# A change to a kernel

A Trainium2 kernel in Tile for eight cores. Each change is traced through the code before it is run; then its result is given, and at the end why.

## The inputs

From the reference program:

~~~python
kernel_name = 'mk_adaln_ffn_d1_seqx_r4_6d815f'
~~~

The reference program's inputs, by name, type and shape, before any split over the cores:

~~~text
x: bfloat16 [64, 64, 256]
cond_512: bfloat16 [64, 128]
L0_cond_down_project: bfloat16 [256, 64]
L0_cond_down_gamma: bfloat16 [128, 64]
L0_cond_down_beta: bfloat16 [128, 64]
L0_cond_up_project: bfloat16 [64, 256]
L0_cond_up_gamma: bfloat16 [128, 256]
L0_cond_up_beta: bfloat16 [128, 256]
L0_ffn_attn_norm_w: bfloat16 [256]
L0_ffn_ffn_norm_w: bfloat16 [256]
L0_ffn_qkv_w: bfloat16 [256, 1536]
L0_ffn_qkv_b: bfloat16 [1536]
L0_ffn_proj_w: bfloat16 [1024, 256]
L0_ffn_proj_b: bfloat16 [256]
L0_ffn_attn_sink: bfloat16 [16]
L0_ffn_gate_w: bfloat16 [256, 32]
L0_ffn_gate_b: bfloat16 [32]
L0_ffn_W_up: bfloat16 [32, 256, 512]
L0_ffn_W_down: bfloat16 [32, 256, 256]
~~~

## The kernel

This version passes the check below.

~~~python
import numpy as np
import concourse.bass as bass
from concourse import mybir
from concourse.libnrt import PhysicalAddress, get_dma_mask_from_physical, logical_to_physical_core_id
BF = mybir.dt.bfloat16
F16 = mybir.dt.float16
F32 = mybir.dt.float32
AF = mybir.ActivationFunctionType
ALU = mybir.AluOpType
AX = mybir.AxisListType
def input_shard_spec():
    ax = ("core_a", "core_b", "hbm")
    return {"x": (ax, None, None), "cond_512": (ax, None)}
def const_tables():
    pos = np.arange(64, dtype=np.float32) / 32.0
    inv = (1.0 / 150000.0 ** (np.arange(0, 64, 2, dtype=np.float32) / 64.0)).astype(np.float32)
    f = inv[:, None] * pos[None, :]
    cos = np.repeat(np.cos(f), 2, axis=0)
    sin = np.repeat(np.sin(f), 2, axis=0)
    cos = np.concatenate([cos, cos], 0)
    sin = np.concatenate([sin, sin], 0)
    rope = np.stack([cos, sin, cos / 8, sin / 8, sin / 8, -cos / 8], 1)
    ident = np.eye(128, dtype=np.float32)
    q = np.arange(128) % 64
    mask = np.where(np.arange(64)[None, :] > q[:, None], -1e30, 0.0).astype(np.float32)
    tri = (np.arange(128)[:, None] < np.arange(32)[None, :]).astype(np.float32)
    ev = np.arange(128, dtype=np.float32)[:, None]
    iota = np.broadcast_to(np.arange(128, dtype=np.float32)[None, :], (128, 128))
    return np.concatenate([ident, rope.reshape(128, 384), mask, tri, ev, iota], 1).astype(np.float32)
def bc(ap, axis, n):
    a = ap.unsqueeze(axis)
    shp = list(a.shape)
    shp[axis] = n
    return a.to_broadcast(shp)
def kernel(tc, ins, outs):
    nc = tc.nc
    E = 32
    x, cond = ins["x"], ins["cond_512"]
    L = {k[3:]: v for k, v in ins.items() if k.startswith("L0_")}
    import contextlib
    with contextlib.ExitStack() as st:
        wp = st.enter_context(tc.sbuf_pool(name="wp", bufs=1))
        bp = st.enter_context(tc.sbuf_pool(name="bp", bufs=1))
        sp = st.enter_context(tc.sbuf_pool(name="sp", bufs=2))
        pp = st.enter_context(tc.psum_pool(name="pp", bufs=3))
        cur = [0]
        nc.scalar.preload_act_table_set("natural_log_exp_and_others") if hasattr(nc.scalar, "preload_act_table_set") else nc.preload_act_table_set("natural_log_exp_and_others")
        def bank(dt=F32, shape=(128, 512), g=None):
            return pp.tile(list(shape), dt, name=f"bk{cur[0] if g is None else g}")
        def W(shape, dt, name):
            return wp.tile(list(shape), dt, name=name)
        ya = pp.tile([128, 4, 256], F32, name="ya", bufs=1)
        ones = W([128, 128], BF, "ones")
        nc.vector.memset(ones[:], 1.0)
        for _ in range(7):
            nc.tensor.matmul(ya[:, 0:2, :].rearrange("p i n -> p (i n)"), ones[:], bc(ones[:], 1, 4), start=True, stop=True, skip_group_check=True)
        x_sb = bp.tile([128, 4, 256], BF, name="x_sb")
        cond_sb = W([8, 128], BF, "cond_sb")
        ctab = W([128, 128], F32, "ctab")
        ctr = bp.tile([128, 609], F32, name="big")
        dgb = W([128, 2, 64], BF, "dgb")
        ugb = W([128, 2, 256], BF, "ugb")
        pd = W([128, 2, 64], BF, "pd")
        pu = W([128, 256], BF, "pu")
        wq = W([128, 2, 512], BF, "wq")
        wqs = bp.tile([128, 4096], BF, name="yT")
        wqv = wqs[:, 0:2048].rearrange("p (k n) -> p k n", k=2)
        qbv = W([1, 256], BF, "qbv")
        wo = W([128, 8, 256], BF, "wo")
        wg = W([128, 2, 32], BF, "wg")
        gb = W([1, 32], BF, "gb")
        wup = W([128, E, 2, 512], BF, "wup")
        wdn = W([128, E, 2, 256], BF, "wdn")
        tabs = nc.inline_tensor(const_tables(), name="ctabs")
        qkvb = L["ffn_qkv_b"]
        vr = W([24, 64], BF, "vr")
        nr = W([6, 128], BF, "nr")
        srow = W([1, 16], BF, "srow")
        nc.sync.dma_start(out=x_sb[:], in_=x[:, :, :].flatten().rearrange("(i p d) -> p i d", p=128, d=256))
        nc.scalar.dma_start(out=cond_sb[:], in_=cond[:, :])
        nc.sync.dma_start(out=ctab[:, 0:128], in_=tabs[:, 0:128])
        nc.sync.dma_start(out=ctr[:], in_=tabs[:, 128:737])
        nc.scalar.dma_start(out=dgb[:, 0, :], in_=L["cond_down_gamma"][:, :])
        nc.scalar.dma_start(out=dgb[:, 1, :], in_=L["cond_down_beta"][:, :])
        nc.scalar.dma_start(out=pd[:], in_=L["cond_down_project"][:, :].rearrange("(k p) h -> p k h", p=128))
        nc.sync.dma_start(out=ugb[:, 0, :], in_=L["cond_up_gamma"][:, :])
        nc.sync.dma_start(out=ugb[:, 1, :], in_=L["cond_up_beta"][:, :])
        nc.sync.dma_start(out=pu[0:64, :], in_=L["cond_up_project"][:, :])
        nc.sync.dma_start(out=pu[64:128, :], in_=L["cond_up_project"][:, :])
        nc.sync.dma_start(out=wqv, in_=L["ffn_qkv_w"][:, 0:1024].rearrange("(k p) n -> p k n", p=128))
        nc.sync.dma_start(out=wq[:], in_=L["ffn_qkv_w"][:, 1024:1536].rearrange("(k p) n -> p k n", p=128))
        nc.gpsimd.dma_start(out=nr[0:2, :], in_=L["ffn_attn_norm_w"][:].rearrange("(k p) -> k p", p=128))
        nc.gpsimd.dma_start(out=nr[2:4, :], in_=L["ffn_ffn_norm_w"][:].rearrange("(k p) -> k p", p=128))
        nc.gpsimd.dma_start(out=nr[4:6, :], in_=L["ffn_proj_b"][:].rearrange("(k p) -> k p", p=128))
        nc.gpsimd.dma_start(out=vr[:], in_=qkvb[:].rearrange("(r d) -> r d", d=64))
        nc.gpsimd.dma_start(out=srow[:], in_=L["ffn_attn_sink"][:].unsqueeze(0))
        nc.gpsimd.dma_start(out=qbv[:], in_=qkvb[1280:1536].unsqueeze(0))
        nc.gpsimd.dma_start(out=gb[:], in_=L["ffn_gate_b"][:].unsqueeze(0))
        wov = L["ffn_proj_w"][:, :].rearrange("(g h r d) n -> h d g r n", g=2, h=2, r=4)
        for hh in range(2):
            for g in range(2):
                nc.sync.dma_start(out=wo[hh * 64:hh * 64 + 64, g * 4:g * 4 + 4, :], in_=wov[hh][:, g])
        nc.sync.dma_start(out=wg[:], in_=L["ffn_gate_w"][:, :].rearrange("(k p) n -> p k n", p=128))
        for e in range(0, E, 4):
            nc.sync.dma_start(out=wup[:, e:e + 4].rearrange("p e k n -> p (e k) n"),
                              in_=L["ffn_W_up"][e:e + 4].rearrange("e (k p) n -> p (e k) n", p=128))
            nc.sync.dma_start(out=wdn[:, e:e + 4].rearrange("p e k n -> p (e k) n"),
                              in_=L["ffn_W_down"][e:e + 4].rearrange("e (k p) n -> p (e k) n", p=128))
        idb = W([128, 128], BF, "idb")
        idh = W([128, 128], F16, "idh")
        rope = W([128, 6, 64], F16, "rope")
        maskt = W([128, 64], BF, "maskt")
        nc.vector.tensor_copy(idb[:], ctab[:, 0:128])
        nc.gpsimd.tensor_copy(idh[:], ctab[:, 0:128])
        nc.gpsimd.tensor_copy(rope[:].rearrange("p a b -> p (a b)"), ctr[:, 0:384])
        nc.gpsimd.tensor_copy(maskt[:], ctr[:, 384:448])
        S0, S1, S2, N1, ST = 20, 17, 13, 76, 4
        SS = S1 + S2
        trib = W([32, 32], BF, "trib")
        nc.gpsimd.tensor_copy(trib[:], ctr[0:32, 448:480])
        iop = W([32, N1], F32, "iop")
        nc.gpsimd.tensor_scalar(iop[:], ctr[0:32, 481:481 + N1], 1.0, None, op0=ALU.add)
        evb = W([32, 1], BF, "evb")
        nc.gpsimd.tensor_copy(evb[:], ctr[0:32, 480:481])
        tvb = W([32, 4], BF, "tvb")
        for i in range(4):
            nc.gpsimd.memset(tvb[:, i:i + 1], float(i))
        onesf = W([128, 128], F32, "onesf")
        nc.vector.memset(onesf[:], 1.0)
        nhalf = W([128, 1], F32, "nhalf")
        nc.vector.memset(nhalf[:], -0.5)
        vrr = W([24, 64], BF, "vrr")
        v2_ = vr[:].rearrange("p (j t) -> p t j", t=2)
        r2_ = vrr[:].rearrange("p (j t) -> p t j", t=2)
        nc.gpsimd.tensor_scalar(r2_[:, 0], v2_[:, 1], -1.0, None, op0=ALU.mult)
        nc.gpsimd.tensor_copy(r2_[:, 1], v2_[:, 0])
        wkr = W([128, 2, 256], BF, "wkr")
        for k in range(2):
            src = wq[:, k, 0:256].rearrange("p (j t) -> p t j", t=2)
            dst = wkr[:, k, :].rearrange("p (j t) -> p t j", t=2)
            nc.gpsimd.tensor_scalar(dst[:, 0], src[:, 1], -1.0, None, op0=ALU.mult)
            nc.gpsimd.tensor_copy(dst[:, 1], src[:, 0])
        wqp = W([128, 2, 8, 128], BF, "wqp")
        condT = W([128, 8], BF, "condT")
        t = bank(BF, (128, 1024))
        nc.tensor.transpose(t[:, 0:8], cond_sb[:], idb[0:8, 0:8])
        nc.vector.tensor_copy(condT[:], t[:, 0:8])
        xT = W([128, 2, 512], BF, "xT")
        t = bank(BF, (128, 1024))
        for k in range(2):
            for i in range(4):
                nc.tensor.transpose(t[:, k * 512 + i * 128:k * 512 + i * 128 + 128], x_sb[:, i, k * 128:k * 128 + 128], idb[:])
        for k in range(2):
            nc.scalar.copy(xT[:, k, :], t[:, k * 512:k * 512 + 512])
        cdx = sp.tile([128, 8, 64], BF, name=f"ab{cur[0]}", bufs=2)
        nc.vector.tensor_copy(cdx[:], bc(condT[:], 2, 64))
        wd = sp.tile([128, 2, 8, 64], BF, name=f"pT{cur[0]}", bufs=1)
        dbb = sp.tile([128, 8, 64], BF, name=f"kt{cur[0]}", bufs=2)
        for hb in range(2):
            t = bank()
            t4 = t[:].rearrange("p (b two h) -> p b two h", b=4, two=2)
            for b in range(4):
                bb = hb * 4 + b
                nc.tensor.matmul(t[:, b * 128:b * 128 + 128], condT[:, bb:bb + 1].to_broadcast([128, 128]),
                                 dgb[:].rearrange("p a h -> p (a h)"), start=True, stop=True)
            nc.vector.tensor_tensor(wd[:, :, hb * 4:hb * 4 + 4, :], bc(pd[:], 2, 4), bc(t4[:, :, 0, :], 1, 2), op=ALU.mult)
            nc.scalar.copy(dbb[:, hb * 4:hb * 4 + 4, :], t4[:, :, 1, :])
        act = W([128, 4, 64], BF, "act")
        t = bank()
        for i in range(4):
            for par in range(2):
                b = 2 * i + par
                o = t[par * 64:par * 64 + 64, i * 64:i * 64 + 64]
                for n, lhs in enumerate([wd[:, 0, b, :], wd[:, 1, b, :], dbb[:, b, :], dbb[:, b, :]]):
                    nc.tensor.matmul(o, lhs, xT[:, n % 2, b * 64:b * 64 + 64], start=(n == 0), stop=(n == 3))
        nc.scalar.activation(act[:].rearrange("p i t -> p (i t)"), t[:, 0:256], AF.Relu)
        h0 = bp.tile([128, 2, 512], F32, name="h0")
        wu = sp.tile([128, 4, 256], BF, name="p20", bufs=1)
        ubb = sp.tile([128, 4, 256], BF, name="p21", bufs=1)
        for i in range(4):
            t = bank()
            nc.tensor.matmul(t[:], cdx[:, 2 * i:2 * i + 2, :].rearrange("p a h -> p (a h)"),
                             ugb[:].rearrange("p a h -> p (a h)"), start=True, stop=True)
            nc.vector.tensor_tensor(wu[:, i, :], pu[:], t[:, 0:256], op=ALU.mult)
            nc.scalar.copy(ubb[:, i, :], t[:, 256:512])
        for par in range(2):
            t = bank()
            t4 = t[:].rearrange("p (d i q) -> p d i q", d=2, i=4)
            ph = slice(par * 64, par * 64 + 64)
            for d in range(2):
                nc.tensor.matmul(t4[:, d], idb[:], xT[:, d, :].rearrange("p (i a q) -> p a i q", a=2, q=64)[:, par],
                                 start=(d == 0), stop=False, skip_group_check=True)
            for d in range(2):
                for i in range(4):
                    for lhs in (wu, ubb):
                        nc.tensor.matmul(t4[:, d, i, :], lhs[ph, i, d * 128:d * 128 + 128],
                                         act[ph, i, :], start=False, stop=True, skip_group_check=True)
            for d in range(2):
                o = h0[:, d, :].rearrange("p (i a q) -> p a i q", a=2, q=64)[:, par]
                if par == 0:
                    nc.scalar.copy(o, t4[:, d])
                else:
                    nc.vector.tensor_copy(o, t4[:, d])
        vec = W([128, 26], F32, "vec")
        t = bank(BF, (128, 1024))
        for hh in range(2):
            nc.tensor.transpose(t[hh * 64:hh * 64 + 64, 0:24], vr[:], idb[0:24, 0:24])
            nc.tensor.transpose(t[hh * 64:hh * 64 + 64, 24:48], vrr[:], idb[0:24, 0:24])
        nc.tensor.transpose(t[:, 48:54], nr[:], idb[0:6, 0:6])
        t2 = bank()
        for hh in range(2):
            nc.tensor.matmul(t2[hh * 64:hh * 64 + 64, 0:16], ones[0:1, 0:64], srow[:], start=True, stop=True)
        nc.tensor.matmul(t2[:, 16:48], ones[0:1, :], gb[:], start=True, stop=True)
        for hh in range(2):
            hs = slice(hh * 64, hh * 64 + 64)
            nc.vector.tensor_copy(vec[hs, 0:8].rearrange("p (g r) -> p g r", g=2),
                                  t[hs, 0:16].rearrange("p (g h r) -> p h g r", g=2, h=2)[:, hh])
            nc.vector.tensor_copy(vec[hs, 8:10], t[hs, 16 + hh:20:2])
            nc.vector.tensor_copy(vec[hs, 10:12], t[hs, 40 + hh:44:2])
            nc.vector.tensor_copy(vec[hs, 18:26].rearrange("p (g r) -> p g r", g=2),
                                  t2[hs, 0:16].rearrange("p (g h r) -> p h g r", g=2, h=2)[:, hh])
        nc.vector.tensor_copy(vec[:, 12:18], t[:, 48:54])
        gbb = W([128, 32], F32, "gbb")
        nc.vector.tensor_copy(gbb[:], t2[:, 16:48])
        qbf = vec[:, 0:8]
        kbf = [vec[:, 8:10], vec[:, 10:12]]
        nwf = vec[:, 12:16].rearrange("p (a k) -> p a k", a=2)
        pbf = vec[:, 16:18]
        sinkf = vec[:, 18:26]
        for k in range(2):
            for g in range(2):
                nc.vector.tensor_copy(wqp[:, k, g * 4:g * 4 + 4, :].rearrange("p r (h d) -> p r h d", h=2),
                                      wqv[:, k, g * 512:g * 512 + 512].rearrange("p (h r d) -> p r h d", h=2, r=4))
        wgs = W([128, 2, 32], F32, "wgs")
        for k in range(2):
            nc.gpsimd.tensor_scalar(wgs[:, k, :], wg[:, k, :], nwf[:, 1, k:k + 1], None, op0=ALU.mult)
        epsc = W([128, 1], F32, "epsc")
        nc.gpsimd.memset(epsc[:], 1e-5)
        rst = {}
        rtok = {}
        def rms_a(src, g, fast=True, tok=False, mid=None):
            cur[0] = g
            ts = slice(g * 256, g * 256 + 256)
            sq = sp.tile([128, 2, 256], BF, name=f"sq{g}", bufs=1)
            if False:
                nc.scalar.activation(sq[:], src[:, :, ts], AF.Square, scale=1.0 / 16)
            else:
                for k in range(2):
                    nc.scalar.activation(sq[:, k, :], src[:, k, ts], AF.Square, scale=1.0 / 16)
            t = bank()
            if fast:
                if tok:
                    for j in range(2):
                        for k in range(2):
                            nc.tensor.matmul(t[:, 256 + j:257 + j], sq[:, k, j * 128:j * 128 + 128], ones[:, 0:1], start=(k == 0), stop=(k == 1))
                    rs = rtok[g] = sp.tile([128, 2], F32, name=f"rs{g}", bufs=1)
                    nc.scalar.activation(rs[:], t[:, 256:258], AF.Ln, bias=epsc[:])
                    nc.scalar.activation(rs[:], rs[:], AF.Exp, scale=-0.5)
                    if mid:
                        mid()
                for k in range(2):
                    nc.tensor.matmul(t[:, 0:256], ones[:], sq[:, k, :], start=(k == 0), stop=(k == 1))
                rb = sp.tile([128, 256], F32, name=f"dg{g}", bufs=1)
                nc.scalar.activation(rb[:], t[:, 0:256], AF.Ln, bias=epsc[:])
                nc.scalar.activation(rb[:], rb[:], AF.Exp, scale=-0.5)
                rst[g] = rb
                return
            for j in range(2):
                for k in range(2):
                    nc.tensor.matmul(t[:, 256 + j:257 + j], sq[:, k, j * 128:j * 128 + 128], ones[:, 0:1], start=(k == 0), stop=(k == 1))
            rs = sp.tile([128, 2], F32, name=f"rs{g}", bufs=1)
            nc.vector.tensor_scalar(rs[:], t[:, 256:258], 1e-5, None, op0=ALU.add)
            nc.gpsimd.tensor_tensor(rs[:], rs[:], nhalf[:].to_broadcast([128, 2]), op=ALU.pow)
            rst[g] = rtok[g] = rs
        def rms_b(src, out, wsel, g, fast=True, eng=None, part=None):
            cur[0] = g
            ts = slice(g * 256, g * 256 + 256)
            if fast or part == 1:
                rb = rst[g]
            else:
                dg = sp.tile([128, 256], F32, name=f"dg{g}", bufs=1)
                for j in range(2):
                    nc.vector.tensor_scalar(dg[:, j * 128:j * 128 + 128], ctab[:, 0:128], rst[g][:, j:j + 1], None, op0=ALU.mult)
                rb = bank()
                for j in range(2):
                    nc.tensor.matmul(rb[:, j * 128:j * 128 + 128], onesf[:], dg[:, j * 128:j * 128 + 128], start=True, stop=True)
                rst[g] = rb
            if part == 0:
                return
            if eng is not None:
                for k in range(2):
                    eng.tensor_tensor(out[:, k, ts], xw[:, k, :], rb[:, 0:256], op=ALU.mult)
                return
            for k in range(2):
                nc.vector.scalar_tensor_tensor(out[:, k, ts], src[:, k, ts], nwf[:, wsel, k:k + 1], rb[:, 0:256], op0=ALU.mult, op1=ALU.mult)
        hT = bp.tile([128, 2, 512], F16, name="hT")
        h2 = bp.tile([128, 2, 512], F16, name="h2")
        v_sb = W([128, 4, 256], F16, "v_sb")
        kr = W([128, 2, 2, 512], F16, "kr")
        qr = bp.tile([128, 8, 2, 512], F16, name="big")
        yT = bp.tile([128, 4096], F16, name="yT")[:].rearrange("p (c t) -> p c t", c=8)
        x2 = h0
        kst, qst = {}, {}
        def k_mm(g, gp):
            cur[0] = g
            ts = slice(g * 256, g * 256 + 256)
            ab = sp.tile([128, 2, 256], F16, name=f"ab{g}", bufs=2)
            t = bank()
            for w in range(2):
                for k in range(2):
                    lhs = wq[:, k, gp * 128:gp * 128 + 128] if w == 0 else wkr[:, k, gp * 128:gp * 128 + 128]
                    nc.tensor.matmul(t[:, w * 256:w * 256 + 256], lhs, hT[:, k, ts], start=(k == 0), stop=(k == 1))
            for w in range(2):
                nc.scalar.activation(ab[:, w, :], t[:, w * 256:w * 256 + 256], AF.Identity, bias=kbf[w][:, gp:gp + 1])
            kst[g, gp] = ab
        def k_rope(g, gp):
            ts = slice(g * 256, g * 256 + 256)
            ab = kst[g, gp]
            for s in range(2):
                tt = sp.tile([128, 2, 256], F16, name=f"kt{g}", bufs=2)
                nc.vector.tensor_tensor(tt[:].rearrange("p w (b t) -> p w b t", b=4), ab[:].rearrange("p w (b t) -> p w b t", b=4),
                                        bc(rope[:, 2 + 2 * s:4 + 2 * s, :], 2, 4), op=ALU.mult)
                nc.vector.tensor_tensor(kr[:, gp, s, ts], tt[:, 0, :], tt[:, 1, :], op=ALU.add)
        def q_mm(g, c0):
            cur[0] = g
            ts = slice(g * 256, g * 256 + 256)
            t = bank()
            qa = qst[g, c0] = sp.tile([128, 2, 256], F16, name=f"qa{g}", bufs=2 + 2 * g)
            for c in (c0, c0 + 1):
                for k in range(2):
                    nc.tensor.matmul(t[:, (c - c0) * 256:(c - c0) * 256 + 256], wqp[:, k, c, :], hT[:, k, ts], start=(k == 0), stop=(k == 1))
            for c in (c0, c0 + 1):
                nc.scalar.activation(qa[:, c - c0, :], t[:, (c - c0) * 256:(c - c0) * 256 + 256], AF.Identity, bias=qbf[:, c:c + 1])
        def q_rope(g, c0):
            ts = slice(g * 256, g * 256 + 256)
            qa = qst[g, c0]
            for c in (c0, c0 + 1):
                nc.vector.tensor_tensor(qr[:, c, :, ts].rearrange("p s (b t) -> p s b t", b=4),
                                        bc(qa[:, c - c0, :].rearrange("p (b t) -> p b t", b=4), 1, 2),
                                        bc(rope[:, 0:2, :], 2, 4), op=ALU.mult)
        def vpart(g):
            cur[0] = g
            t = bank()
            for i in (2 * g, 2 * g + 1):
                o = t[:, (i % 2) * 256:(i % 2) * 256 + 256]
                for k in range(2):
                    nc.tensor.matmul(o, hT[:, k, i * 128:i * 128 + 128], wq[:, k, 256:512], start=(k == 0), stop=False)
                nc.tensor.matmul(o, ones[0:1, :], qbv[:], start=False, stop=True)
            nc.scalar.copy(v_sb[:, 2 * g:2 * g + 2, :], t[:].rearrange("p (i n) -> p i n", i=2))
        p2s = {}
        sst = {}
        def qk(b):
            cur[0] = b // 4
            if b % 2 == 0:
                p2s[b // 2] = sp.tile([128, 8, 2, 64], F16, name=f"p2{cur[0]}", bufs=1)
            S = bank(F32, (128, 8, 64))
            nc.tensor.matmul(S[:].rearrange("p c k -> p (c k)"), idb[:], bc(maskt[:], 1, 8), start=True, stop=False, skip_group_check=True)
            for c in range(8):
                for s in range(2):
                    for hh in range(2):
                        hs = slice(hh * 64, hh * 64 + 64)
                        nc.tensor.matmul(S[hs, c, :], qr[hs, c, s, b * 64:b * 64 + 64], kr[hs, c // 4, s, b * 64:b * 64 + 64],
                                         start=False, stop=True, skip_group_check=True)
            sst[b] = dict(S=S)
        def smax(*bs):
            for b in bs:
                cur[0] = b // 4
                mx = sst[b]["mx"] = sp.tile([128, 8], F32, name=f"mx{cur[0]}", bufs=3)
                nc.vector.tensor_reduce(mx[:], sst[b]["S"][:], axis=AX.X, op=ALU.max)
            for b in bs:
                cur[0] = b // 4
                mx = sst[b]["mx"]
                nc.vector.tensor_tensor(mx[:], mx[:], sinkf, op=ALU.max)
                es = sst[b]["es"] = sp.tile([128, 8], F32, name=f"es{cur[0]}", bufs=3)
                nc.gpsimd.tensor_tensor(es[:], sinkf, mx[:], op=ALU.subtract)
        def sexp(*bs):
            for b in bs:
                cur[0] = b // 4
                mx = sst[b]["mx"]
                dd = sp.tile([128, 512], F32, name=f"dd{cur[0]}", bufs=2)
                nc.vector.tensor_tensor(dd[:].rearrange("p (c k) -> p c k", c=8), sst[b]["S"][:], bc(mx[:], 2, 64), op=ALU.subtract)
                es = sst[b]["es"]
                pe = sst[b]["pe"] = sp.tile([128, 8, 64], F16, name=f"pe{cur[0]}", bufs=3 - cur[0])
                nc.scalar.activation(pe[:].rearrange("p c k -> p (c k)"), dd[:], AF.Exp)
                nc.scalar.activation(es[:], es[:], AF.Exp)
        def snorm(*bs, split=False):
            sms = []
            for b in bs:
                cur[0] = b // 4
                sm = sp.tile([128, 8], F32, name=f"sm{cur[0]}", bufs=2)
                nc.vector.tensor_reduce(sm[:], sst[b]["pe"][:], axis=AX.X, op=ALU.add)
                sms.append(sm)
            for b, sm in zip(bs, sms):
                nc.vector.tensor_tensor(sm[:], sm[:], sst[b]["es"][:], op=ALU.add)
            for b, sm in zip(bs, sms):
                nc.vector.reciprocal(sm[:], sm[:])
            for b, sm in zip(bs, sms):
                eng = nc.vector if split and b % 2 else nc.gpsimd
                eng.tensor_tensor(p2s[b // 2][:, :, b % 2, :], sst[b]["pe"][:], bc(sm[:], 2, 64), op=ALU.mult)
        pTs = {}
        def turnp(i):
            cur[0] = i // 2
            p2 = p2s[i]
            pT = pTs[i] = sp.tile([128, 8, 128], F16, name=f"pT{cur[0]}", bufs=1)
            t = bank(F16, (128, 1024))
            ts = (t, bank(F16, (128, 1024)) if i == 1 else t)
            for c in range(8):
                nc.tensor.transpose(ts[c // 4][:, c * 128:c * 128 + 128], p2[:, c].rearrange("p a k -> p (a k)"), idh[:])
            for gp in range(2):
                t = ts[gp]
                cp = nc.vector.tensor_copy if gp and i == 1 else nc.scalar.copy
                cp(pT[:, gp * 4:gp * 4 + 4].rearrange("p c t -> p (c t)"), t[:, gp * 512:gp * 512 + 512])
        def attend(i):
            cur[0] = i // 2
            pT = pTs[i]
            for par in range(2):
                yp = bank()
                y4 = yp[:].rearrange("p (g r q) -> p g r q", g=2, r=4)
                ps = slice(par * 64, par * 64 + 64)
                for gp in range(2):
                    for hh in range(2):
                        nc.tensor.matmul(y4[hh * 64:hh * 64 + 64, gp], v_sb[ps, i, (2 * gp + hh) * 64:(2 * gp + hh) * 64 + 64],
                                         pT[ps, gp * 4:gp * 4 + 4, hh * 64:hh * 64 + 64], start=True, stop=True, skip_group_check=True)
                b = 2 * i + par
                cp = nc.vector.tensor_copy if par and i == 1 else nc.scalar.copy
                cp(yT[:, :, b * 64:b * 64 + 64], yp[:].rearrange("p (c q) -> p c q", c=8))
        msk = W([128, 4, 32], BF, "msk")
        cw = W([128, 4, 32], BF, "cw")
        cT = W([32, 512], BF, "cT")
        acb = W([32, 4], BF, "acb")
        slot = W([32, 6], F32, "slot")
        sel0 = W([32, 2, S0], BF, "sel0")
        sel1 = W([32, 4, N1], BF, "sel1")
        CF = S0 + SS
        csel = W([128, CF + N1], F32, "csel")
        L1 = 2 * S0
        LF = L1 + 2 * SS
        LN = LF + 2 * N1
        lst = W([1, LN + 8], mybir.dt.int32, "lst")
        pst = {}
        def proj_mm(i, ds=(0, 1)):
            g = i // 2
            cur[0] = g
            if g not in pst:
                pst[g] = bank()
            t = pst[g]
            for d in ds:
                o = t[:, d * 256 + (i % 2) * 128:d * 256 + (i % 2) * 128 + 128]
                for c in range(8):
                    nc.tensor.matmul(o, wo[:, c, d * 128:d * 128 + 128], yT[:, c, i * 128:i * 128 + 128], start=(c == 0), stop=(c == 7))
        def proj_x2(g):
            ts = slice(g * 256, g * 256 + 256)
            t = pst[g]
            for d in range(2):
                nc.vector.scalar_tensor_tensor(x2[:, d, ts], t[:, d * 256:d * 256 + 256], pbf[:, d:d + 1], h0[:, d, ts], op0=ALU.add, op1=ALU.add)
        def residual(g):
            for i in (2 * g, 2 * g + 1):
                for d in range(2):
                    o = ya[:, i, d * 128:d * 128 + 128]
                    nc.tensor.matmul(o, x2[:, d, i * 128:i * 128 + 128], ctab[:, 0:128], start=(i % 2 == 0 and d == 0), stop=True, skip_group_check=True)
                    nc.tensor.matmul(o, xT[:, d, i * 128:i * 128 + 128], idb[:], start=False, stop=True, skip_group_check=True)
        gst = {}
        def gate_raw(g, js=(0, 1)):
            cur[0] = g
            if ("raw", g) not in gst:
                gst["raw", g] = bank()
            lg = gst["raw", g]
            for i in (2 * g + j for j in js):
                o = lg[:, (i % 2) * 32:(i % 2) * 32 + 32]
                for k in range(2):
                    nc.tensor.matmul(o, x2[:, k, i * 128:i * 128 + 128], wgs[:, k, :], start=(k == 0), stop=(k == 1))
        def gate_a(g, fill=None):
            cur[0] = g
            lg = gst["raw", g]
            lgs = sp.tile([128, 2, 32], F32, name=f"lgs{g}", bufs=1)
            m8 = sp.tile([128, 2, 8], F32, name=f"m8{g}", bufs=1)
            for j in range(2):
                nc.vector.scalar_tensor_tensor(lgs[:, j, :], lg[:, j * 32:j * 32 + 32], rtok[g][:, j:j + 1], gbb[:], op0=ALU.mult, op1=ALU.add)
            gi = slice(2 * g, 2 * g + 2)
            for j in range(2):
                nc.vector.max(m8[:, j, :], lgs[:, j, :])
            nc.vector.tensor_tensor(msk[:, gi, :], lgs[:], bc(m8[:, :, 3], 2, 32), op=ALU.is_ge)
            t = bank()
            for j in range(2):
                nc.tensor.matmul(t[0:32, j:j + 1], msk[:, 2 * g + j, :], ones[:, 0:1], start=True, stop=True)
            if fill:
                fill[0]()
            nc.vector.tensor_scalar(acb[:, gi], t[0:32, 0:2], 0.5, None, op0=ALU.is_ge)
            gd = sp.tile([128, 2, 32], F32, name=f"gd{g}", bufs=1)
            nc.vector.tensor_tensor(gd[:], lgs[:], bc(m8[:, :, 0], 2, 32), op=ALU.subtract)
            nc.scalar.activation(gd[:], gd[:], AF.Exp)
            gst[g] = gd
            if fill:
                fill[1]()
        def gate_b(g, fill=None):
            cur[0] = g
            gi = slice(2 * g, 2 * g + 2)
            rk = bank()
            a0, a1 = acb[:, 2 * g:2 * g + 1], acb[:, 2 * g + 1:2 * g + 2]
            nc.tensor.matmul(rk[0:32, 0:2], trib[:], acb[:, gi], start=True, stop=g == 1, skip_group_check=True)
            if g == 0:
                nc.tensor.matmul(rk[0:32, 1:2], ones[0:32, 0:32], a0, start=False, stop=True, skip_group_check=True)
                nc.tensor.matmul(rk[0:32, 2:3], ones[0:32, 0:32], a0, start=False, stop=True, skip_group_check=True)
                nc.tensor.matmul(rk[0:32, 2:3], ones[0:32, 0:32], a1, start=False, stop=True, skip_group_check=True)
                nc.vector.scalar_tensor_tensor(slot[:, 4:6], rk[0:32, 0:2], 1.0, acb[:, gi], op0=ALU.add, op1=ALU.mult)
                nc.vector.tensor_tensor(sel0[:], bc(iop[:, 0:S0], 1, 2), bc(slot[:, 4:6], 2, S0), op=ALU.is_equal)
                if fill:
                    fill()
                lists(sel0, [0, 1], 0, 0, S0)
                nc.vector.tensor_scalar(ov[:], rk[0:32, 2:3], -float(S0), 0.0, op0=ALU.add, op1=ALU.max)
                nc.gpsimd.tensor_scalar(slot[:, 0:2], slot[:, 4:6], -float(S0), None, op0=ALU.add)
                nc.gpsimd.tensor_scalar(ov[:], ov[:], 1.0, None, op0=ALU.add)
            else:
                nc.vector.scalar_tensor_tensor(slot[:, 2:3], rk[0:32, 0:1], ov[:], acb[:, 2:3], op0=ALU.add, op1=ALU.mult)
                nc.vector.scalar_tensor_tensor(slot[:, 3:4], rk[0:32, 1:2], 1.0, acb[:, 3:4], op0=ALU.add, op1=ALU.mult)
                nc.vector.tensor_tensor(sel1[:, 0:3, 0:S1], bc(iop[:, 0:S1], 1, 3), bc(slot[:, 0:3], 2, S1), op=ALU.is_equal)
                nc.vector.tensor_tensor(sel1[:, 3, 0:S2], iop[:, 0:S2], slot[:, 3:4].to_broadcast([32, S2]), op=ALU.is_equal)
                if fill:
                    fill()
                lists(sel1, range(3), L1, 0, S1, S2)
        def gate_c0(g):
            if ("gs", g) in gst:
                return
            gd = gst[g]
            nc.vector.tensor_tensor(gd[:], gd[:], msk[:, 2 * g:2 * g + 2, :], op=ALU.mult)
            gs = gst["gs", g] = sp.tile([128, 2], F32, name=f"gs{g}", bufs=1)
            nc.vector.tensor_reduce(gs[:], gd[:], axis=AX.X, op=ALU.add)
        def gate_c(g):
            cur[0] = g
            gi = slice(2 * g, 2 * g + 2)
            gd = gst[g]
            gate_c0(g)
            gs = gst["gs", g]
            nc.vector.reciprocal(gs[:], gs[:])
            nc.vector.tensor_tensor(cw[:, gi, :], gd[:], bc(gs[:], 2, 32), op=ALU.mult)
            t = bank(BF, (128, 1024))
            for j in range(2):
                nc.tensor.transpose(t[0:32, j * 128:j * 128 + 128], cw[:, 2 * g + j, :], idb[:])
            nc.vector.tensor_copy(cT[:, g * 256:g * 256 + 256], t[0:32, 0:256])
        def gate_d(g):
            cur[0] = g
            if g == 0:
                weights(sel0, [0, 1], 0, 0, S0)
            else:
                weights(sel1, range(3), S0, 0, S1, S2)
        ov = W([32, 1], F32, "ov")
        def lists(sel, tiles, base, lo, hi, more=0):
            m = hi - lo
            n = m + more
            t = bank()
            for q in range(2):
                for j, i in enumerate(tiles):
                    nc.tensor.matmul(t[0:1, q * n:q * n + m], evb[:] if q == 0 else tvb[:, i:i + 1], sel[:, i, lo:hi],
                                     start=(j == 0), stop=(j == len(tiles) - 1))
                if more:
                    nc.tensor.matmul(t[0:1, q * n + m:q * n + n], evb[:] if q == 0 else tvb[:, 3:4], sel[:, 3, 0:more], start=True, stop=True)
            nc.vector.tensor_copy(lst[:, base + 2 * lo:base + 2 * (lo + n)].rearrange("p (s q) -> p q s", q=2),
                                  t[0:1, 0:2 * n].rearrange("p (q s) -> p q s", q=2))
        def weights(sel, tiles, base, lo, hi, more=0):
            m = hi - lo
            n = m + more
            t = bank()
            for j, i in enumerate(tiles):
                nc.tensor.matmul(t[:, 0:m], cT[:, i * 128:i * 128 + 128], sel[:, i, lo:hi], start=(j == 0), stop=(j == len(tiles) - 1))
            if more:
                nc.tensor.matmul(t[:, m:n], cT[:, 384:512], sel[:, 3, 0:more], start=True, stop=True)
            if lo:
                nc.vector.tensor_copy(csel[:, base + lo:base + lo + n], t[:, 0:n])
            else:
                h = hi if base == 0 else ST
                nc.vector.tensor_scalar(csel[:, base:base + h], t[:, 0:h], 0.5, None, op0=ALU.mult)
                if h < n:
                    nc.vector.tensor_copy(csel[:, base + h:base + n], t[:, h:n])
        wupf = wup[:].rearrange("p e k n -> p e (k n)")
        wdnf = wdn[:].rearrange("p e k n -> p e (k n)")
        PE = mybir.EngineType.PE
        def mg():
            st_["r"] += 1
            return st_["r"] % 2 if "both" in st_ else 0
        def up_mm(ve, vt):
            ug = bank(g=mg())
            for k in range(2):
                nc.tensor.matmul(ug[:], h2[:, k, bass.ds(vt * 128, 128)], wupf[:, bass.ds(ve, 1), k * 512:k * 512 + 512].rearrange("p a n -> p (a n)"),
                                 start=(k == 0), stop=(k == 1))
            return ug
        def up(ve, vt, ccol, use_tanh, ug=None):
            if ug is None:
                ug = up_mm(ve, vt)
            if use_tanh:
                tu = sp.tile([128, 512], F32, name="dd0", bufs=2)
                nc.scalar.activation(tu[:, 0:256], ug[:, 256:512], AF.Tanh, scale=0.5)
                if use_tanh == 1:
                    nc.scalar.activation(tu[:, 256:512], ug[:, 0:256], AF.Copy, scale=ccol)
                return ug, tu
            sg = sp.tile([128, 256], BF, name="sg", bufs=2)
            nc.scalar.activation(sg[:], ug[:, 256:512], AF.Silu)
            return ug, sg
        def mix(ug, sg, ccol, use_tanh):
            hm = sp.tile([128, 256], BF, name="hm", bufs=3)
            if use_tanh:
                nc.vector.scalar_tensor_tensor(sg[:, 0:256], sg[:, 0:256], 1.0, ug[:, 256:512], op0=ALU.add, op1=ALU.mult)
                if use_tanh == 1:
                    nc.gpsimd.tensor_tensor(hm[:], sg[:, 0:256], sg[:, 256:512], op=ALU.mult)
                else:
                    nc.vector.scalar_tensor_tensor(hm[:], ug[:, 0:256], ccol, sg[:, 0:256], op0=ALU.mult, op1=ALU.mult)
            else:
                nc.vector.scalar_tensor_tensor(hm[:], ug[:, 0:256], ccol, sg[:], op0=ALU.mult, op1=ALU.mult)
            return hm
        def turn(hm):
            tp = bank(BF, (128, 1024), g=mg())
            for f in range(2):
                nc.tensor.transpose(tp[:, f * 128:f * 128 + 128], hm[:, f * 128:f * 128 + 128], idb[:])
            hT_ = sp.tile([128, 256], BF, name="hmT", bufs=3)
            nc.scalar.copy(hT_[:], tp[:, 0:256])
            return hT_
        def down(ve, vt, hT_):
            for f in range(2):
                nc.tensor.matmul(ya[:, bass.ds(vt, 1), :].rearrange("p a n -> p (a n)"), hT_[:, f * 128:f * 128 + 128],
                                 wdnf[:, bass.ds(ve, 1), f * 256:f * 256 + 256].rearrange("p a n -> p (a n)"),
                                 start=False, stop=True, skip_group_check=True)
        def load(a, n):
            v = nc.values_load_multi_w_load_instructions(lst[0:1, a:a + 2 * n] if isinstance(a, int) else lst[0:1, bass.ds(a, 2 * n)], engines=(PE,), min_val=0, max_val=E - 1,
                                                         skip_runtime_bounds_check_because="an index by construction")[1]
            return [(v[2 * j], nc.s_assert_within(v[2 * j + 1], 0, 3, skip_runtime_bounds_check_because="an index by construction")) for j in range(n)]
        st_ = dict(vals=[], ug={}, hm={}, ht={}, s=0, r=0, pre={})
        NT = S0 + SS
        def form(j):
            return 0 if j >= S0 + ST else 1 if j < 9 else 2
        def moe(n):
            for _ in range(n):
                s = st_["s"]
                vals, ug, hm, ht = st_["vals"], st_["ug"], st_["hm"], st_["ht"]
                if s < S0 and s % 5 == 0 and s:
                    vals += load(2 * s, 5)
                elif S0 <= s < NT and (s - S0) % 6 == 0:
                    vals += load(L1 + 2 * (s - S0), 6)
                dp = lambda j: 3 if form(j) else 2
                for j in sorted(hm):
                    if j + dp(j) <= s:
                        ht[j] = turn(hm.pop(j))
                if s == S0 + ST:
                    nc.scalar.preload_act_table_set("silu_and_others") if hasattr(nc.scalar, "preload_act_table_set") else nc.preload_act_table_set("silu_and_others")
                if s < NT:
                    ug[s] = up(*vals[s], csel[:, s:s + 1], form(s), st_["pre"].pop(s, None))
                if 1 <= s < NT + 1:
                    hm[s - 1] = mix(*ug.pop(s - 1), csel[:, s - 1:s], form(s - 1))
                for j in sorted(ht):
                    if j + dp(j) + 1 <= s:
                        down(*vals[j], ht.pop(j))
                st_["s"] += 1
        def warm(n):
            for _ in range(n):
                nc.tensor.matmul(ya[:, 0:2, :].rearrange("p i n -> p (i n)"), idb[:], bc(idb[:], 1, 4), start=True, stop=True, skip_group_check=True)
        def fill(n):
            t = bank(g=1)
            for _ in range(n):
                nc.tensor.matmul(t[:], idb[:], bc(idb[:], 1, 4), start=True, stop=True, skip_group_check=True)
        order = st.enter_context(contextlib.ExitStack())
        order.enter_context(tc.manual_schedule())
        rms_a(h0, 0)
        warm(2)
        rms_b(h0, hT, 0, 0)
        k_mm(0, 0)
        q_mm(0, 0)
        k_mm(0, 1)
        q_mm(0, 2)
        k_rope(0, 0)
        q_rope(0, 0)
        rms_a(h0, 1)
        k_rope(0, 1)
        q_rope(0, 2)
        q_mm(0, 4)
        q_mm(0, 6)
        rms_b(h0, hT, 0, 1)
        q_rope(0, 4)
        q_rope(0, 6)
        vpart(0)
        warm(2)
        qk(0)
        qk(1)
        k_mm(1, 0)
        k_mm(1, 1)
        smax(0, 1)
        sexp(0, 1)
        qk(2)
        q_mm(1, 0)
        qk(3)
        smax(2, 3)
        q_mm(1, 2)
        q_mm(1, 4)
        snorm(0, 1)
        q_mm(1, 6)
        vpart(1)
        sexp(2, 3)
        warm(5)
        snorm(2, 3, split=True)
        turnp(0)
        k_rope(1, 0)
        warm(4)
        attend(0)
        warm(1)
        turnp(1)
        k_rope(1, 1)
        proj_mm(0, (0,))
        attend(1)
        q_rope(1, 0)
        q_rope(1, 2)
        proj_mm(0, (1,))
        proj_mm(1)
        proj_x2(0)
        gate_raw(0, (0,))
        xw = sp.tile([128, 2, 256], F32, name="pT0", bufs=1)
        for k in range(2):
            nc.gpsimd.tensor_scalar(xw[:, k, :], x2[:, k, 0:256], nwf[:, 1, k:k + 1], None, op0=ALU.mult)
        rms_a(x2, 0, tok=True, mid=lambda: gate_raw(0, (1,)))
        q_rope(1, 4)
        warm(3)
        gate_a(0)
        nc.scalar.preload_act_table_set("exp_and_others") if hasattr(nc.scalar, "preload_act_table_set") else nc.preload_act_table_set("exp_and_others")
        rms_b(x2, h2, 1, 0, eng=nc.gpsimd)
        gate_b(0, lambda: (warm(1), gate_c0(0)))
        warm(1)
        st_["vals"] += load(0, 1)
        st_["pre"][0] = up_mm(*st_["vals"][0])
        gate_c(0)
        st_["vals"] += load(2, 4)
        q_rope(1, 6)
        qk(4)
        gate_d(0)
        smax(4)
        moe(1)
        qk(5)
        sexp(4)
        moe(1)
        smax(5)
        qk(6)
        sexp(5)
        residual(0)
        moe(1)
        smax(6)
        snorm(4, 5, split=True)
        moe(1)
        qk(7)
        sexp(6)
        moe(1)
        smax(7)
        turnp(2)
        moe(1)
        sexp(7)
        attend(2)
        moe(1)
        snorm(6, 7, split=True)
        moe(1)
        proj_mm(2)
        moe(1)
        turnp(3)
        moe(1)
        attend(3)
        moe(2)
        proj_mm(3)
        proj_x2(1)
        gate_raw(1)
        rms_a(x2, 1, False)
        residual(1)
        moe(1)
        gate_a(1, (lambda: rms_b(x2, h2, 1, 1, False, part=0), lambda: rms_b(x2, h2, 1, 1, False, part=1)))
        fill(2)
        moe(1)
        gate_b(1, lambda: gate_c0(1))
        fill(1)
        moe(1)
        fill(1)
        gate_c(1)
        moe(1)
        gate_d(1)
        st_["both"] = True
        every = bp.tile([128, 7 * 1024], BF, name="big")
        parts = (every[:, 0:7 * 768].rearrange("p (r i d) -> p r i d", r=7, i=3), every[:, 7 * 768:7 * 1024].rearrange("p (r i d) -> p r i d", r=7, i=1))
        ob = bp.tile([128, 4, 256], BF, name="x_sb")
        out_v = outs[0][:, :, :].flatten().rearrange("(r i p d) -> p r i d", r=8, i=4, p=128)
        cc = st.enter_context(tc.collective(replica_groups=[list(range(8))], shared_outs=[every[:]], sems=2))
        def send(c, tiles):
            n = len(tiles)
            t0 = tiles[0]
            for arm in tc.SwitchCoreId([mybir.EngineType.Pool, mybir.EngineType.SP], n=128):
                r = arm.logical % 8
                root = arm.logical - r
                def phys(q):
                    return logical_to_physical_core_id(root + q, arm.node_id_4)
                def mask(q):
                    return get_dma_mask_from_physical(phys(q), phys(0))
                if r:
                    pa = PhysicalAddress.from_phys(phys(0), node_id=arm.node_id_4)
                    cc.remote_dma(parts[c][:, r - 1].rearrange("p i d -> p (i d)"), ob[:, t0:t0 + n, :].rearrange("p i d -> p (i d)"),
                                  remote_sem=cc.sems[c], pid=pa.pnc, routing_id=pa.rid, dma_engine_mask=mask(r))
                else:
                    if c == 0:
                        cc.wait_entry_barrier(synchronizes=[every[:]])
                    cc.wait_inc(cc.sems[c], sum(bin(mask(q)).count("1") for q in range(1, 8)), acquire=[parts[c]])
                    nc.sync.dma_start(out=out_v[:, 0, t0:t0 + n], in_=ob[:, t0:t0 + n, :])
                    for i in range(n):
                        nc.sync.dma_start(out=out_v[:, 1:8, t0 + i], in_=parts[c][:, :, i])
        def rest(count, first, tiles, cap):
            with tc.If(count > first):
                k = len(tiles)
                a = tiles[0]
                nc.vector.tensor_tensor(sel1[:, a:a + k, first:cap], bc(iop[:, first:cap], 1, k), bc(slot[:, a:a + k], 2, cap - first), op=ALU.is_equal)
                lists(sel1, tiles, LF, first, cap)
                weights(sel1, tiles, CF, first, cap)
                with tc.For_i(first, count, 1) as s:
                    ve, vt = load(s * 2 + LF, 1)[0]
                    c1 = csel[:, bass.ds(s + CF, 1)]
                    down(ve, vt, turn(mix(*up(ve, vt, c1, False), c1, False)))
        moe(S0 + 1 - st_["s"])
        t = bank()
        for i in range(3):
            nc.tensor.matmul(t[0:1, 0:1], acb[:, i:i + 1], ones[0:32, 0:1], start=(i == 0), stop=(i == 2))
        nc.tensor.matmul(t[0:1, 1:2], acb[:, 3:4], ones[0:32, 0:1], start=True, stop=True)
        nc.vector.tensor_scalar(lst[:, LN:LN + 1], t[0:1, 0:1], -float(S0), 0.0, op0=ALU.add, op1=ALU.max)
        nc.vector.tensor_copy(lst[:, LN + 1:LN + 2], t[0:1, 1:2])
        moe(3)
        n012, n3 = (nc.values_load(lst[0:1, LN + j:LN + j + 1], min_val=0, max_val=m, skip_runtime_bounds_check_because="a count of flags") for j, m in ((0, N1), (1, 32)))
        moe(S0 + S1 + 3 - st_["s"])
        rest(n012, S1, [0, 1, 2], N1)
        nc.vector.tensor_copy(ob[:, 0, :], ya[:, 0, :])
        moe(1)
        nc.vector.tensor_copy(ob[:, 1, :], ya[:, 1, :])
        moe(1)
        nc.vector.tensor_copy(ob[:, 2, :], ya[:, 2, :])
        send(0, [0, 1, 2])
        moe(NT + 3 - st_["s"])
        rest(n3, S2, [3], 32)
        nc.vector.tensor_copy(ob[:, 3, 0:128], ya[:, 3, 0:128])
        nc.scalar.copy(ob[:, 3, 128:256], ya[:, 3, 128:256])
        send(1, [3])
        order.close()
~~~

## The check

Each version is built for the chip and then run in the instruction-level simulator with its race detector on. The run must end, and the outputs must be finite and agree with the reference within bounds. A version can fail by a data race, a semaphore race, a deadlock, NaN or inf, wrong values, a read of memory that it has not written, or a refusal by the build. The simulator fills memory that was never written with NaN and refuses most reads of bytes that still belong to an earlier tile. Tile gives a tile its slot at its first write; tiles of one tag take their slots in the order in which the code first writes them, while other ready work may be reordered; a deadlock over slots is found when the kernel is built. The race detector takes semaphore waits and drains, with what follows from them, as order. Queue order serves between TensorE's matmuls and transposes, except in the row-tile case below; on another engine it does not order a compute instruction's write after an earlier compute instruction's read, whatever the distance. It also counts as data races, when nothing orders them, two engines on one PSUM bank and 32-partition quadrant, reads included; two matmuls from different row tiles of one tiling mode into one bank and quadrant; and two Pool instructions in which different Q7 cores both read or both write the same 16 partitions, the cores being counted from each operand's start partition. A wait on an engine's compute instruction covers its earlier compute instructions. Most reads of SBUF or PSUM bytes last written under another tensor's name are refused, padding included.

## Change 1, to the kernel above

~~~diff
--- before.py
+++ after.py
@@ -564,13 +564,7 @@
                 nc.tensor.matmul(t[:, 0:m], cT[:, i * 128:i * 128 + 128], sel[:, i, lo:hi], start=(j == 0), stop=(j == len(tiles) - 1))
             if more:
                 nc.tensor.matmul(t[:, m:n], cT[:, 384:512], sel[:, 3, 0:more], start=True, stop=True)
-            if lo:
-                nc.vector.tensor_copy(csel[:, base + lo:base + lo + n], t[:, 0:n])
-            else:
-                h = hi if base == 0 else ST
-                nc.vector.tensor_scalar(csel[:, base:base + h], t[:, 0:h], 0.5, None, op0=ALU.mult)
-                if h < n:
-                    nc.vector.tensor_copy(csel[:, base + h:base + n], t[:, h:n])
+            nc.vector.tensor_scalar(csel[:, base + lo:base + lo + n], t[:, 0:n], 0.5, None, op0=ALU.mult)
         wupf = wup[:].rearrange("p e k n -> p e (k n)")
         wdnf = wdn[:].rearrange("p e k n -> p e (k n)")
         PE = mybir.EngineType.PE
@@ -625,7 +619,7 @@
         st_ = dict(vals=[], ug={}, hm={}, ht={}, s=0, r=0, pre={})
         NT = S0 + SS
         def form(j):
-            return 0 if j >= S0 + ST else 1 if j < 9 else 2
+            return 1 if j < 7 else 2
         def moe(n):
             for _ in range(n):
                 s = st_["s"]
@@ -634,12 +628,10 @@
                     vals += load(2 * s, 5)
                 elif S0 <= s < NT and (s - S0) % 6 == 0:
                     vals += load(L1 + 2 * (s - S0), 6)
-                dp = lambda j: 3 if form(j) else 2
+                dp = lambda j: 3 if j < S0 + ST else 2
                 for j in sorted(hm):
                     if j + dp(j) <= s:
                         ht[j] = turn(hm.pop(j))
-                if s == S0 + ST:
-                    nc.scalar.preload_act_table_set("silu_and_others") if hasattr(nc.scalar, "preload_act_table_set") else nc.preload_act_table_set("silu_and_others")
                 if s < NT:
                     ug[s] = up(*vals[s], csel[:, s:s + 1], form(s), st_["pre"].pop(s, None))
                 if 1 <= s < NT + 1:
@@ -810,7 +802,7 @@
                 with tc.For_i(first, count, 1) as s:
                     ve, vt = load(s * 2 + LF, 1)[0]
                     c1 = csel[:, bass.ds(s + CF, 1)]
-                    down(ve, vt, turn(mix(*up(ve, vt, c1, False), c1, False)))
+                    down(ve, vt, turn(mix(*up(ve, vt, c1, 2), c1, 2)))
         moe(S0 + 1 - st_["s"])
         t = bank()
         for i in range(3):
~~~

### Trace

1. The diff, hunk by hunk.
 - `weights`: the `if lo` / `else` copy is replaced by one `tensor_scalar` by 0.5 from bank tile `t` into `csel[:, base + lo:base + lo + n]`.
 - `form(j)`: returned 0 for j >= 24, 1 for j < 9, else 2; now 1 for j < 7, else 2.
 - `dp`: 3 if `form(j)` else 2 becomes 3 if `j < S0 + ST` else 2. The preload of `silu_and_others` at s == 24 is dropped.
 - `rest`: `up`/`mix` get 2 in place of False, so the loop uses tag `dd0` and Tanh instead of tag `sg` and Silu.

2. Constants: S0 = 20, S1 = 17, S2 = 13, SS = 30, NT = 50, ST = 4, N1 = 76, CF = 50. `csel` is [128, 126].

3. `weights`, each call. `gate_d(0)` passes base 0, lo 0, hi 20, so n = 20 and `csel[:, 0:20]` is halved, as before. `gate_d(1)` passes base 20, lo 0, hi 17, more 13, so n = 30 and `csel[:, 20:50]` is written from `t[:, 0:30]`. The matmuls write `t[:, 0:17]` and `t[:, 17:30]`, so every column read is written. Formerly only columns 20 to 23 were halved; now 20 to 49 are. `rest(n012, 17, ..., 76)` passes base 50, lo 17: n = 59, giving `csel[:, 67:126]`, which ends exactly at the width. `rest(n3, 13, [3], 32)` gives n = 19 and `csel[:, 63:82]`. The source is one fp32 PSUM tensor on VectorE and the output is fp32 SBUF, which is legal.

4. Does the halving match every consumer? silu(u) = u·0.5·(1 + tanh(u/2)). `up` computes `AF.Tanh, scale=0.5`, and `mix` forms (tanh + 1)·u and multiplies by the other half and `ccol`. The missing 0.5 is in `csel`. Consumers are `moe` for j = 0..49, where `form` is now never 0, and the loop in `rest`, which passes 2 to both `up` and `mix`. No caller of the Silu branch remains, so no halved column meets Silu and no unhalved column meets Tanh. Values agree, and `tu` is fp32 where `sg` was bf16, so rounding is no worse.

5. `form` for j = 7 and 8. These move from form 1 to form 2. In form 1 ACT writes `tu[:, 256:512]` and Pool multiplies; in form 2 only `tu[:, 0:256]` is written, and of `sg` `mix` reads only `sg[:, 0:256]`. Is an unwritten half read? No: the only read of `sg[:, 256:512]` is under `use_tanh == 1`, and `up` and `mix` both take `form` of the same j: `form(s)` at s, `form(s - 1)` one trip later.

6. Operands of form 2 on VectorE. The first instruction takes in0 = `tu` in SBUF and in1 = `ug[:, 256:512]` in PSUM; the second takes in0 = `ug[:, 0:256]` in PSUM, pointer scalar `csel`, in1 = `tu`. Each has one PSUM tensor, inside the limit the Trainium skill's PSUM page gives. All start at partition 0. In the loop, `c1` is a register-offset scalar; it was already the VectorE scalar in the old loop, and form 2 never hands it to ScalarE.

7. `dp` by hand. The old value was 3 where `form(j)` was nonzero, that is j < 24, and 2 otherwise. The new test `j < 24` gives the same numbers. For j = 23: turn at s = 26, down at s = 27. For j = 24: turn at s = 26, down at 27. For j = 49: turn at s = 51, down at s = 52. `moe(NT + 3 - s)` runs through s = 52, so the last one drains. The `hm` tag with 3 buffers sees the old order of writes and turns.

8. Slots of `dd0`, bufs 2. At trip s `up(s)` writes a new `tu`, then `mix(s - 1)` reads the previous one. Two are live, and the write at s needs the slot of s - 2, whose `mix` stands at trip s - 1, earlier in the code. That already held for j up to 23. `sexp` with b >= 4 uses `dd1`; with b < 4 it precedes the first trip. Apart from the loop in `rest`, no later claimant of `dd0` appears, so the wait always points backwards.

9. `dd0` across `rest`. Before the first `rest`, trips 0 to 39 have run, so `tu` of j = 39 is written and unread until trip 40. The tile of j = 38 was consumed at trip 39, leaving one free slot. The loop body needs one `tu` per iteration, so it fits. Does iteration two overwrite `tu` while VectorE still reads? The default back edge of `For_i` is drain plus barriers, and within the iteration the dependency is tracked. At the second `rest` trips through 52 have run; no `tu` is live. The slot question closes.

10. PSUM banks in the loop and in `moe`. `ug` is read by ACT for Tanh and by VectorE twice, where ACT and VectorE once each read it. These are same-bank reads from two engines; the first VectorE instruction also depends on Tanh's output in `tu`, so Tanh's read has completed, and in form 2 ACT makes no other read of `ug`. The next matmul into the slot waits for the tile's release after both VectorE reads. The in-place write of `tu` followed by its read on VectorE is a tracked read-after-write, with a semaphore from the framework.

11. Activation tables. `exp_and_others` is preloaded after `gate_a(0)`. The Trainium skill's ScalarE page lists tanh with exp in that set and cheap functions such as copy in every set. After that point the functions are Exp, Tanh, Square, Copy and the plain copies; `rms_a(x2, 1, False)` takes the VectorE/Pool path without Ln. Silu is gone, so nothing needs the dropped load. The page also says a pass places a load before any activation needing one.

12. Space: tag `sg` loses its 2 × 512 bytes per partition and `dd0` keeps its size, so the total falls.

13. Forecast: no fault was followed to a failure. The riskiest new access is `tu` of j = 39 held across the loop in `rest`; it is closed by `bufs=2` on `dd0`, with j = 38 already consumed by `mix` at trip 39. A pass is expected.

Verdict before the run: it passes the check (chance of passing: 93 in 100).

### Result

The version passed the check.

## Why change 1 passed

A near version deadlocked:

~~~text
concourse.bass_interp.DeadlockException: Deadlock detected!
Tile bk1_2100 (needed by I-2098, BassTileConditionalBlock from kernel.py::796) is waiting for a slot of tag 'bk1' (without tag= or offset=, a tile's tag is its name) of pool 'pp' (bufs=3); only 1 of that tag's slots is held (by bk1_2088), but this control-flow block can't start until as many are free as its body uses.
If the tiles on a line above must be live at the same time, raise bufs= for their tag or give some of them another tag.
Core 0, ins I-2145, InstTensorCopy from kernel.py::817 deadlocked waiting for instruction I-2144, InstMatmult from kernel.py::612 to complete in instruction I-2145
[cut]
~~~

From that version to this one:

~~~diff
--- before.py
+++ after.py
@@ -629,5 +629,5 @@
                 elif S0 <= s < NT and (s - S0) % 6 == 0:
                     vals += load(L1 + 2 * (s - S0), 6)
-                dp = lambda j: 3 if form(j) else 2
+                dp = lambda j: 3 if j < S0 + ST else 2
                 for j in sorted(hm):
                     if j + dp(j) <= s:
~~~

The place most likely to break is the first `rest`, where the `If` cannot start until PSUM slots for its body are free. `mg()` alternates bk0 and bk1, and trips 0 to 39 precede it, with `ug[39]` still unmixed.

In the passing version `3 if j < S0 + ST else 2` makes trip 26 turn both j = 23 and j = 24. By trip 39 there are 40 ups and 38 turns, so r = 78 and `ug[39]` lies on bk0. With `cur[0]` = 1, the body takes bk1 for `lists` and `weights`; its up (r = 79) is the third bk1 tile and its turn (r = 80) is on bk0. Three free bk1 slots suffice.

In the near version `form(j)` is never 0, so the delay is always 3 and no trip turns twice. There are 40 ups and 37 turns, r = 77, so `ug[39]` sits on bk1. The body still uses three bk1 tiles (`lists`, `weights`, the turn at r = 79), with two free. The message states this rule: one slot held by bk1_2088 (likely `ug[39]`), and the block waits. Its `mix` stands after the block.

The same line lets `down` of j = 49 run at trip 52. With delay 3 it would fall at trip 53, which never comes (not run).

On a chip. No chip run of this version is shown, and a pass in the simulator leaves that open.

The trace in hindsight. The forecast was right. Step 7 decided it: it showed that the new `dp` keeps the old delays, including the double turn at trip 26 and the last `down` at trip 52. It did not carry this on to `mg()` and the bk0/bk1 tags. Step 9 checked only `dd0` across `rest`, and step 10 did not count bank slots for the block, so the near version's deadlock stayed unseen. The result settles that the control-flow block finds its slots, that dropping the table load leaves the values right in the simulator, and that the halved `csel` columns match the Tanh form on the paths that ran.

To carry over. When a change alters the delays of a software pipeline whose tiles alternate between pool tags by a counter, recount the parity at each control-flow block: which tag the tile held across it uses, and how many slots of that tag the body needs. Also check that the last item still drains.
